# A change to a kernel

A Trainium2 kernel in raw Bass. Each change is traced through the code before it is run; then its result is given, and at the end why.

## The inputs

From the reference program:

~~~python
kernel_name = 'mk_flamingo_gated_d2_seqx_r8_c51c4e'
~~~

The reference program's inputs, by name, type and shape:

~~~text
x: float32 [8, 128, 512]
ctx_4096: float32 [8, 128, 512]
g_xattn: float32 [2]
g_ffn: float32 [2]
L0_xattn_Wq: float32 [512, 4096]
L0_xattn_Wk: float32 [512, 1024]
L0_xattn_Wv: float32 [512, 1024]
L0_xattn_Wo: float32 [4096, 512]
L0_xattn_q_norm_w: float32 [128]
L0_xattn_k_norm_w: float32 [128]
L0_ffn_A: float32 [8, 16, 512]
L0_ffn_B: float32 [8, 512, 16]
L0_ffn_Wr: float32 [8, 512]
L0_ffn_br: float32 [8]
L1_xattn_Wq: float32 [1536, 512]
L1_xattn_Wk: float32 [384, 512]
L1_xattn_Wv: float32 [384, 512]
L1_xattn_Wo: float32 [512, 1536]
L1_ffn_W_gate: float16 [1792, 512]
L1_ffn_W_up: float16 [1792, 512]
L1_ffn_W_down: float16 [512, 1792]
~~~

## The kernel

This version passes the check below. Parts that the changes do not touch are left out, as marked.

~~~python
from contextlib import ExitStack
import concourse.bass as bass
from concourse import mybir
F32 = mybir.dt.float32
F32R = mybir.dt.float32r
F16 = mybir.dt.float16
ALU = mybir.AluOpType
ACT = mybir.ActivationFunctionType
AX = mybir.AxisListType
P = 128
BATCH, SEQ, D = 8, 128, 512
KC = D // P
# ... lines 13 to 18 left out
QT_OPS = 5
# ... lines 20 to 44 left out
class AttentionSems:
    def __init__(self, sem, normed):
# ... lines 47 to 53 left out
        else:
            self.qcp_done, self.qt_done, self.qthi_done, self.qlo_done = (
                sem(n) for n in ("qcp_done", "qt_done", "qthi_done", "qlo_done"))
# ... lines 57 to 83 left out
        self.olo_done = sem("olo_done")
# ... lines 85 to 108 left out
def kv_tile(L, g, b):
    two, three = later(L, g, b, 2), later(L, g, b, 3)
    return three if three is not None and three[0] is L0 else two if two is not None and two[0] is L1 else None
# ... lines 112 to 126 left out
def q_low_written(g, b):
    if first_group(g, b):
        return b + 1
    return g * (NT // 2 * QT_OPS) + (NT - NT // 2 * QT_OPS + (b // 2 + 1) * QT_OPS)
# ... lines 131 to 142 left out
def beside(L, g, b):
    norm = lora = second = None
    if is_at(L, g, L0, 0) and b + EARLY + 2 < NT:
        norm = (0, b + EARLY + 2)
    if is_at(L, g, L0, L0.groups - 1) or is_at(L, g, L1, 0):
        n = b if L is L0 else NT + b
        norm, lora, second = ((1, n - 2) if 0 <= n - 2 < NT else None,
# ... lines 150 to 153 left out
    return norm, lora, second
def scales_ahead(L, g, b):
    return is_at(L, g, L0, L0.groups - 1) and b == NT - 4
def build(nc, a):
    with ExitStack() as ctx:
# ... lines 159 to 282 left out
        bank = [ctx.enter_context(nc.psum_tensor(f"bank{i}", [P, 512], F32)) for i in range(8)]
# ... lines 284 to 309 left out
        lora_rsum, lora_prob, lora_scaled, lora_turned = (
            sem(f"lora_{n}") for n in ("rsum", "prob", "scaled", "turned"))
# ... lines 312 to 319 left out
        def load_context(eng, t):
            src = a["ctx_t"].rearrange("(k p) n -> p k n", p=P)
            eng.dma_start(context_slot(t), src[:, :, t * P:(t + 1) * P]).then_inc(in_ctx[t % CS], 16)
# ... lines 323 to 355 left out
        def qT_moves(L):
            rest = P - L.hd
            first, last = chunks(bank[6][:, :], 2), bank[3][:, 0:2 * P]
            heads = [(slice(0, L.hd), slice(0, 2), first[0:L.hd].rearrange("p c (s q) -> p c s q", s=2)),
                     (slice(0, L.hd), slice(2, 3), last[0:L.hd].rearrange("p (c s q) -> p c s q", c=1, s=2))]
            for c, src in enumerate((first[L.hd:P, 0, :], first[L.hd:P, 1, :], last[L.hd:P, :])):
                heads.append((slice(rest * c, rest * (c + 1)), slice(L.oc, NH),
                              src.rearrange("p (c s q) -> p c s q", c=1, s=2)))
            return heads
# ... lines 365 to 372 left out
        def wait_prior(eng, L, g, b, pick, per):
            if not starts(g, b):
                eng.wait_ge(pick(attn[L.name]), count(g, b, per, 0))
            elif L is L1:
                eng.wait_ge(pick(attn[L0.name]), L0.tiles * per)
# ... lines 378 to 387 left out
        def _(sp):
# ... lines 389 to 407 left out
            for n, name in enumerate(("q_norm_w", "k_norm_w")):
                sp.dma_start((q_weight, k_weight)[n], a[name].partition_broadcast(P)).then_inc(in_small, 16)
            sp.dma_start(xt[:, EARLY:NB, :], x_src[:, EARLY:NB, :]).then_inc(in_x_rest, 16)
            for n, name in enumerate(("g_xattn", "g_ffn")):
# ... lines 412 to 460 left out
        def _(pe):
# ... lines 462 to 471 left out
            def tile_of(src, k, t):
                return at(src, slice(None), k, slice(t * P, (t + 1) * P))
# ... lines 474 to 476 left out
            def norm_turn(n, t):
                pe.wait_ge(norm[n].xn, t + 1)
                if n == 0 and t >= 2:
                    pe.wait_ge(norm[0].lo, 1 if t == 2 else t)
                if n == 3 and t >= 1 and t != NT - 2:
                    pe.wait_ge(norm[3].lo, t)
                b = bank[norm_bank(n, t)]
                for k in range(KC):
                    last = pe.transpose(b[:, k * P:(k + 1) * P], xn[xn_slot(n, t)][:, k * P:(k + 1) * P], ident[:, :])
                last.then_inc(norm[n].turned, 1)
            def kv_proj(L, g, b, sources=(0, 1)):
# ... lines 488 to 499 left out
                for i in sources:
                    src = (cT, xT)[i]
# ... lines 502 to 506 left out
                    for k in range(KC):
                        if tile == 0 and i == 0 and k % 2 == 0:
                            pe.wait_ge(s.wkv_lo, gb * 2 + (k // 2 + 1))
                        last = mm3(out, tile_of(src, k, tile), cols(wkv, k, L.kvw), start=k == 0, stop=k == KC - 1)
# ... lines 511 to 537 left out
            def q_turned(L, g, b, half):
                s = attn[L.name]
                gb, tile = g + b // NT, b % NT
                if half == 0:
                    pe.wait_ge(s.qlo_done, q_low_written(*earlier(L, g, b)[1:]))
# ... lines 543 to 571 left out
            def scores(L, g, b):
# ... lines 573 to 576 left out
                else:
                    pe.wait_ge(s.klo_done, count(g, b, 1, 1))
                    pe.wait_ge(s.qlo_done, q_low_written(g, b))
# ... lines 580 to 586 left out
            def values(L, g, b, second=None):
                s = attn[L.name]
                if second is not None:
                    pe.wait_ge(norm[2].lo, second + 1)
                for i in range(2):
                    pe.wait_ge(s.cast_done[i], count(g, b, 2, 2))
                if not starts(g, b):
                    pe.wait_ge(s.olo_done, count(g, b, L.op, 0))
                elif L is L1:
                    pe.wait_ge(attn[L0.name].olo_done, L0.tiles)
# ... lines 597 to 601 left out
            def project(L, g, b, beside_norm=None):
                s = attn[L.name]
                gb, tile = g + b // NT, b % NT
                pe.wait_ge(s.olo_done, count(g, b, L.op, L.op))
                if beside_norm is not None and norm_bank(*beside_norm) == 5:
                    pe.wait_ge(norm[beside_norm[0]].lo, beside_norm[1] + 1)
                if not starts(g, b):
                    pe.wait_ge(s.yadd_done, count(g, b, 1, 0))
                elif L is L1:
                    pe.wait_ge(attn[L0.name].yadd_done, L0.tiles)
                for c in range(L.oc):
                    if tile == 0:
                        pe.wait_ge(s.wo_lo, gb * L.oc + (c + 1))
                    last = mm3(bank[5][:, :], at(oT, slice(None), c, slice(None)),
                               at(wo, slice(None), c, slice(None)), start=c == 0, stop=c == L.oc - 1)
                last.then_inc(s.y_done, 1)
            def lora_project(t):
                pe.wait_ge(norm[1].lo, t + 1)
                if t >= 1:
                    pe.wait_ge(lora_added, t)
                pe.wait_ge(lw_lo, 2)
                for k in range(KC):
                    last = mm3(bank[2][:, 0:LW], tile_of(xT, k, t), at(lw, slice(None), k, slice(None)),
                               start=k == 0, stop=k == KC - 1)
                last.then_inc(lora_proj, 1)
            def lora_turn(t):
                pe.wait_ge(lora_scaled, t + 1)
                pe.transpose(bank[2][:, 0:P], lora_act[t % 2], ident[:, :]
                             ).then_inc(lora_turned, 1)
            def lora_project_out(t):
                pe.wait_ge(lora_lo, t + 1)
                mm3(bank[2][:, :], at(tT, slice(None), 0, slice(None)),
                    at(lb, slice(None), 0, slice(None)), start=True, stop=True).then_inc(lora_out, 1)
            def step(L, g, b):
                beside_norm, lora, second = beside(L, g, b)
                one, two, three, prev = (later(L, g, b, n) for n in (1, 2, 3, -1))
                kv = kv_tile(L, g, b)
                if kv is not None:
                    kv_proj(*kv)
                if lora is not None:
# ... lines 642 to 654 stand in the diff
                    q_turned(*two, 1)
                elif three is not None:
# ... lines 657 to 664 stand in the diff
                if two is not None and two[0] is L1 and three is None:
                    k_turn(*two)
# ... lines 667 to 675 stand in the diff
            awake(22)
            norm_turn(0, 0)
            norm_turn(0, 1)
            awake(10)
            q_proj(L0, 0, 0)
            kv_proj(L0, 0, 0)
            q_proj(L0, 0, 1)
            kv_proj(L0, 0, 1)
            norm_turn(0, 2)
            kv_proj(L0, 0, 2, (0,))
            scores(L0, 0, 0)
            kv_proj(L0, 0, 2, (1,))
            norm_turn(0, 3)
            q_proj(L0, 0, 2)
            def gate_up(n):
                half, m = divmod(n, MT)
                toks = slice(half * HALF, (half + 1) * HALF)
                if m < MS:
                    pe.wait_ge(ff_cast, 2 * m + 2)
                else:
                    pe.wait_ge(in_ff[2 if m < ML else 3], 48 if m < ML else 64)
                if n < 3:
                    if n > 0:
                        pe.wait_ge(ff_hidden, n)
                    banks = (bank[6], bank[7])
                else:
                    pe.wait_ge(ff_hidden, max(n - 1, 3))
                    banks = (bank[4 + n % 2], bank[6 + n % 2])
                if n == 3:
                    pe.wait_ge(attn[L1.name].yadd_done, L1.tiles)
                if n == 4:
                    pe.wait_ge(norm[3].lo, NT)
                for w, out, done in ((ff_w(0, m), banks[0], ff_gate), (ff_w(1, m), banks[1], ff_up)):
                    for k in range(KC):
                        for i, x_part in enumerate(xT):
                            last = pe.matmul(out[:, :], w[:, k, :], x_part[:, k, toks],
                                             start=k == 0 and i == 0, stop=k == KC - 1 and i == 1)
                    last.then_inc(done, 1)
            def down(n):
# ... lines 715 to 717 left out
                for i, ready in enumerate((ff_hi, ff_lo)):
# ... lines 719 to 736 left out
            norm_turn(3, NT - 4)
# ... lines 738 to 741 left out
            norm_turn(3, NT - 3)
# ... lines 743 to 748 left out
            norm_turn(3, NT - 2)
            gate_up(3)
            norm_turn(3, NT - 1)
# ... lines 752 to 757 left out
        def _(act):
            def copy(out, in_):
                return act.activation(out, in_, ACT.Copy)
            def norm_hi(n, t):
                act.wait_ge(norm[n].turned, t + 1)
                copy(xT[0][:, :, t * P:(t + 1) * P], chunks(bank[norm_bank(n, t)][:, :], KC)
                     ).then_inc(norm[n].hi, 1)
# ... lines 765 to 809 left out
            def qt_evac(L, g, b):
                s = attn[L.name]
                act.wait_ge(s.qt_done, count(g, b, 1, 1))
                copy(flat(qT[b % 2][0])[0:L.hd, :], bank[6][0:L.hd, :]).then_inc(s.qthi_done, 1)
            def qt_two_evac(L, g, b):
                s = attn[L.name]
                act.wait_ge(s.q_done, q_projected(g, b))
                for rows, heads, src in qT_moves(L):
                    copy(qT_two[rows, 0, heads], src).then_inc(s.qthi_done, 1)
# ... lines 819 to 833 left out
            def o_evac(L, g, b):
# ... lines 835 to 837 left out
                for rows, cs, prows, pcols in head_moves(L):
                    copy(oT[0][rows, cs, :], chunks(bank[4][prows, pcols], cs.stop - cs.start)
# ... lines 840 to 845 left out
            def q_hi(L, g, k):
                s = attn[L.name]
                act.wait_ge(s.in_q, g * 32 + 32)
                for out, in_ in zip(q_block(L, g, wq[0], k), raw_q_block(L, g, k)):
# ... lines 850 to 858 left out
            def lora_act_hi(t):
                act.wait_ge(lora_turned, t + 1)
                copy(tT[0][:, 0, :], bank[2][:, 0:P]).then_inc(lora_hi, 1)
# ... lines 862 to 866 left out
            def step(L, g, b):
                beside_norm, lora, second = beside(L, g, b)
                one, two, three = (later(L, g, b, n) for n in (1, 2, 3))
                kv = kv_tile(L, g, b)
                new_kv, new_q = new_weights(L, g, b)
                new_o = b == 1
                if b == 0 and is_at(L, g, L0, L0.groups - 1):
                    s = attn[L0.name]
                    act.wait_ge(s.wq_lo, L0.groups)
                    act.wait_ge(s.wq_lo_rest, L0.groups * 3)
                    act.dma_start(chunks(raw_q[:, 0:KC * LW], KC),
                                  a["lora_w"].rearrange("(k p) n -> p k n", p=P)).then_inc(in_lora, 16)
                    act.dma_start(raw_q[:, KC * LW:KC * LW + D], a["lora_b"]).then_inc(in_lora, 16)
                if new_o and L is L1:
                    wait_prior(act, L, g, 0, lambda s: s.y_done, 1)
                    o_hi(L, g, 0)
                if new_o:
                    o_hi(L, g, 1)
                if is_at(L, g, L0, L0.groups - 1) and b == 1:
                    lora_weight_hi()
                if kv is not None:
                    kv_evac(*kv)
                load_next(L, g, b)
                if lora is not None:
                    router_exp(lora)
                if new_kv is not None:
                    kv_hi(*new_kv, 0)
                if new_o and L is L0:
                    o_hi(L, g, 2)
                if new_o and is_at(L, g, L0, 0):
                    o_hi(L, g, 3)
                if new_o and L is L1:
                    o_hi(L, g, 2)
                if second is not None and lora is None:
                    norm_hi(2, second)
                if beside_norm is not None and beside_norm[0] == 0:
# ... lines 903 to 918 stand in the diff
                    probs_high(*one, 0)
                if three is not None and three[0] is L0:
                    if one is not None:
                        probs_high(*one, 1)
                    if new_o and not is_at(L, g, L0, 0):
                        o_hi(L, g, 3)
# ... lines 925 to 930 stand in the diff
                        q_hi(*new_q, 1)
                else:
                    if three is not None and by_rows(*three):
                        q_evac(*three)
                    if three is not None and two is not None and two[0] is L1:
# ... lines 936 to 943 stand in the diff
                if three is not None and three[0] is L0:
                    q_high(*three)
                if three is not None and three[0] is L1 and not by_rows(*three) and three[2] % 2:
                    qt_two_evac(*two)
                if new_q is not None and L is L1:
                    q_hi(*new_q, 3)
                    q_hi(*new_q, 0)
                    q_hi(*new_q, 1)
                    q_hi(*new_q, 2)
# ... lines 953 to 959 stand in the diff
                    q_hi(*new_q, 3)
            gate_src, up_src = (a[n].rearrange("(k p) n -> p k n", p=P) for n in ("gate_t", "up_t"))
            def load_staged(b):
                s = attn[L1.name]
                if b == 1:
                    act.wait_ge(s.wq_lo, q_blocks(L1, L1.groups - 1, 1, 1))
                    act.wait_ge(s.wq_lo_rest, q_blocks(L1, L1.groups - 1, 3, 3))
                    act.dma_start(staged[0][0], gate_src[:, :, 0:4 * P]).then_inc(in_ff[0], 16)
                if b == 2:
                    act.dma_start(staged[0][1], up_src[:, :, 0:4 * P]).then_inc(in_ff[0], 16)
                if b == 3:
                    act.wait_ge(s.wkv_lo, L1.groups * 2)
                    act.dma_start(staged[1][0], gate_src[:, :, 4 * P:6 * P]).then_inc(in_ff[0], 16)
                    act.dma_start(staged[1][1], up_src[:, :, 4 * P:6 * P]).then_inc(in_ff[0], 16)
                if b == 4:
                    act.wait_ge(s.wo_lo, L1.groups * L1.oc)
                    act.dma_start(staged[2][0], gate_src[:, :, 6 * P:MS * P]).then_inc(in_ff[0], 16)
                    act.dma_start(staged[2][1], up_src[:, :, 6 * P:MS * P]).then_inc(in_ff[0], 16)
            def load_next(L, g, b):
                s = attn[L.name]
                if not isinstance(g, int) or g < L.groups - 1:
                    nl, ng = L, g + 1
                elif L is L0:
                    nl, ng = L1, 0
                else:
                    load_staged(b)
                    return
                if b == 3 and nl is not L:
                    act.wait_ge(lw_lo, 2)
                    load_q(act, nl, ng, 0)
                if b == 3 or b == 2 and nl is L:
                    act.wait_ge(s.wq_lo, q_blocks(L, g, 1, 1))
                    act.wait_ge(s.wq_lo_rest, q_blocks(L, g, 3, 3))
                    load_q(act, nl, ng, b - 2)
                if b == 2:
                    if raw_kv_at(nl, ng) is not raw_kv:
# ... lines 996 to 1010 left out
            norm_hi(0, 0)
# ... lines 1012 to 1016 left out
            norm_hi(0, 1)
# ... lines 1018 to 1027 left out
            norm_hi(0, 2)
# ... lines 1029 to 1034 left out
            norm_hi(0, 3)
# ... lines 1036 to 1057 left out
            norm_hi(3, NT - 4)
# ... lines 1059 to 1061 left out
            norm_hi(3, NT - 3)
# ... lines 1063 to 1066 left out
            norm_hi(3, NT - 2)
            sigmoid(3)
            norm_hi(3, NT - 1)
# ... lines 1070 to 1074 left out
        def _(dve):
            def low(out, in_, hi):
                return dve.tensor_tensor(out, in_, hi.bitcast(F32), ALU.subtract)
            def norm_stats(n, t):
                if n == 0:
                    dve.wait_ge(in_x if t < EARLY else in_x_rest, 16 if t < NB else 32)
                elif n == 1:
                    dve.wait_ge(attn[L0.name].yadd_done, L0.tiles - NT + t + 1)
                elif n == 2:
                    dve.wait_ge(lora_added, t + 1)
                else:
                    dve.wait_ge(attn[L1.name].yadd_done, L1.tiles - NT + t + 1)
                dve.bn_stats(stats[:, 6 * t:6 * t + 6], xt[:, t, :]).then_inc(norm[n].stats, 1)
                dve.wait_ge(norm[n].stats, t + 1)
                dve.bn_aggr(moments[:, 2 * t:2 * t + 2], stats[:, 6 * t:6 * t + 6]).then_inc(norm[n].moments, 1)
            def norm_scale(n, t):
                dve.wait_ge(norm[n].rstd, t + 1)
                if n in (1, 2) and t >= 1:
                    dve.wait_ge(norm[n].turned, t)
                if n in (0, 3) and t >= 2:
                    dve.wait_ge(norm[n].turned, t - 1)
                dve.tensor_scalar(xn[xn_slot(n, t)], xt[:, t, :], moments[:, 2 * t:2 * t + 1], rstd[:, t:t + 1],
                                  ALU.subtract, ALU.mult).then_inc(norm[n].xn, 1)
            def norm_low(n, t):
                sl = slice(t * P, (t + 1) * P)
                dve.wait_ge(norm[n].hi, t + 1)
                low(xT[1][:, :, sl], chunks(bank[norm_bank(n, t)][:, :], KC), xT[0][:, :, sl]
                    ).then_inc(norm[n].lo, 1)
            def context_low(t):
                sl = slice(t * P, (t + 1) * P)
                dve.wait_ge(ctx_hi, t + 1)
                low(cT[1][:, :, sl], context_slot(t), cT[0][:, :, sl]).then_inc(ctx_lo, 1)
            def kv_low(L, g, b):
                s, hd = attn[L.name], L.hd
                dve.wait_ge(s.vhi_done, count(g, b, 1, 1))
                ps = kv_bank(L, g, b)
                vhi, vlo = v_parts(L, b)
                low(vlo, chunks(ps[:, 0:2 * L.kvw], 2)[:, :, hd:L.kvw], vhi).then_inc(s.vlo_done, 1)
                if L.normed:
                    dve.wait_ge(s.kr_done, count(g, b, 1, 1))
                for i in range(2):
                    out, k_rows = kn[:, i * hd:(i + 1) * hd], ps[:, i * L.kvw:i * L.kvw + hd]
                    if L.normed:
                        dve.scalar_tensor_tensor(out, k_rows, kr[:, 2 * (b % 2) + i:2 * (b % 2) + i + 1], k_weight,
                                                 ALU.mult, ALU.mult).then_inc(s.kn_done, 1)
                    else:
                        dve.tensor_scalar(out, k_rows, float(hd) ** -0.5, None, ALU.mult).then_inc(s.kn_done, 1)
            def k_low(L, g, b):
                s = attn[L.name]
                if L.normed:
                    dve.wait_ge(s.ka_done, count(g, b, 1, 1))
                    dve.tensor_tensor(k_piece[:, 1, :], kn, k_piece[:, 0, :], ALU.subtract).then_inc(s.kb_done, 1)
                else:
                    dve.wait_ge(s.khi_done, count(g, b, 1, 1))
                    hi, lo = (w[0:L.hd, 0, :] for w in kT[b % 2])
                    low(lo, bank[7][0:L.hd, 0:KV], hi).then_inc(s.klo_done, 1)
            def qt_low(L, g, b):
                s = attn[L.name]
                dve.wait_ge(s.qthi_done, count(g, b, 1, 1))
                low(flat(qT[b % 2][1])[0:L.hd, :], bank[6][0:L.hd, :], flat(qT[b % 2][0])[0:L.hd, :]
# ... lines 1135 to 1142 stand in the diff
                dve.wait_ge(s.qa_done, count(g, b, NH, NH))
                for h in range(NH):
                    r = NH * (b % 2) + h
                    dve.scalar_tensor_tensor(q_piece[:, 1, h, :], q_bank(L, g, b)[:, h * P:(h + 1) * P], rq[:, r:r + 1],
                                             q_piece[:, 0, h, :], ALU.mult, ALU.subtract).then_inc(s.qb_done, 1)
            def row_max(L, g, b, i):
                s = attn[L.name]
                dve.wait_ge(s.s_done, count(g, b, 2, i + 1))
                pr = slice(2 * i, 2 * i + 2)
                if L.normed:
                    dve.tensor_reduce(mx[:, pr], chunks(bank[i][:, :], 2), AX.X, ALU.max, negate=True
                                      ).then_inc(s.mx_done, 1)
                    dve.wait_ge(s.mx_done, count(g, b, 2, i + 1))
                    dve.tensor_scalar(nb[:, pr], mx[:, pr], w_max[:, 2:3], None, ALU.mult).then_inc(s.nb_done, 1)
                else:
                    dve.tensor_reduce(nb[:, pr], chunks(bank[i][:, :], 2), AX.X, ALU.max, negate=True
                                      ).then_inc(s.nb_done, 1)
            def rows_inverse(L, g, b, i):
                s = attn[L.name]
                pr = slice(2 * i, 2 * i + 2)
                dve.wait_ge(s.exp_done, count(g, b, NH, 2 * i + 2))
                dve.tensor_scalar(sums_in[:, pr], sums[:, pr], 1.0 / PSCALE, None, ALU.mult).then_inc(s.sc_done, 1)
                dve.wait_ge(s.sc_done, count(g, b, 2, i + 1))
                dve.reciprocal(rs[:, pr], sums_in[:, pr]).then_inc(s.rs_done, 1)
            def probs_low(L, g, b, i):
                s = attn[L.name]
                dve.wait_ge(s.rs_done, count(g, b, 2, i + 1))
                for h in range(2):
                    n = 2 * i + h
                    dve.wait_ge(s.pa_done, count(g, b, NH, n + 1))
                    dve.scalar_tensor_tensor(piece[:, i, 1, h, :], probs[:, n, :], rs[:, n:n + 1],
                                             piece[:, i, 0, h, :], ALU.mult, ALU.subtract).then_inc(s.pb_done, 1)
            def o_low(L, g, b):
                s = attn[L.name]
                for rows, cs, prows, pcols in head_moves(L):
                    dve.wait_ge(s.ohi_done, count(g, b, L.op, L.op))
                    low(oT[1][rows, cs, :], chunks(bank[4][prows, pcols], cs.stop - cs.start),
                        oT[0][rows, cs, :]).then_inc(s.olo_done, 1)
# ... lines 1181 to 1198 left out
                dve.tensor_tensor(lora_act[t % 2].rearrange("p (h r) -> p h r", h=EXPERTS),
                                  bank[2][:, 0:P].rearrange("p (h r) -> p h r", h=EXPERTS),
                                  l8.rearrange("p (h r) -> p h r", r=1).to_broadcast([P, EXPERTS, RANK]),
                                  ALU.mult).then_inc(lora_scaled, 1)
            def lora_low(t):
                dve.wait_ge(lora_hi, t + 1)
                low(tT[1][:, 0, :], bank[2][:, 0:P], tT[0][:, 0, :]).then_inc(lora_lo, 1)
            def lora_add(t):
                dve.wait_ge(lora_out, t + 1)
                dve.scalar_tensor_tensor(xt[:, t, :], bank[2][:, :], tg_lora[:, 0:1], xt[:, t, :],
                                         ALU.mult, ALU.add).then_inc(lora_added, 1)
            def kv_lo(L, g, i):
                s = attn[L.name]
                sl = slice(i * 2 * L.kvw, (i + 1) * 2 * L.kvw)
                dve.wait_ge(s.wkv_hi, g * 2 + (i + 1))
                low(flat(wkv[1])[:, sl], raw_kv_at(L, g)[:, sl], flat(wkv[0])[:, sl]).then_inc(s.wkv_lo, 1)
            def o_lo(L, g, c):
                s = attn[L.name]
                dve.wait_ge(s.wo_hi, g * L.oc + (c + 1))
                low(wo[1][:, c, :], rawo(L)[:, c, :], wo[0][:, c, :]).then_inc(s.wo_lo, 1)
            def q_lo(L, g, k):
                s = attn[L.name]
                dve.wait_ge(s.wq_hi, q_blocks(L, g, KC, q_block_place(L, g, k)))
                for out, in_, hi in zip(q_block(L, g, wq[1], k), raw_q_block(L, g, k), q_block(L, g, wq[0], k)):
                    low(out, in_, hi).then_inc(s.wq_lo_rest, 1)
            def step(L, g, b):
                beside_norm, lora, second = beside(L, g, b)
                one, two, three, prev = (later(L, g, b, n) for n in (1, 2, 3, -1))
                prior = earlier(L, g, b) or (L, g, b)
                kv = kv_tile(L, g, b)
                next_norm, _, next_second = beside(*one)
                ahead, scaled = scales_ahead(L, g, b), scales_ahead(*prior)
                new_kv, new_q = new_weights(L, g, b)
                new_kv = new_kv if new_kv is not None and new_kv[0] is L0 else None
                new_o = L is L0 and b == 1
                if new_o:
# ... lines 1235 to 1244 stand in the diff
                    norm_scale(*beside_norm)
                if one is not None and not (L is L0 and starts(g, b)):
                    row_max(*one, 0)
                    row_max(*one, 1)
                if lora is not None:
                    lora_scale(lora)
                if new_o:
                    o_lo(L, g, 2)
                if new_o and is_at(L, g, L0, 0):
                    o_lo(L, g, 3)
                if new_kv is not None:
# ... lines 1256 to 1265 stand in the diff
                    rows_inverse(*one, 0)
                if kv is not None and kv[0] is L0:
# ... lines 1268 to 1275 stand in the diff
                    probs_low(*one, 0)
                if three is not None and kv is not None and kv[0] is L1:
                    k_low(*kv)
                if one is not None:
                    probs_low(*one, 1)
                if three is None and kv is not None:
                    k_low(*kv)
                if new_o and not is_at(L, g, L0, 0):
                    o_lo(L, g, 3)
                if new_kv is not None:
# ... lines 1286 to 1296 stand in the diff
                if prev is not None:
                    y_add(*prev)
                if new_q is not None and L is L1:
# ... lines 1300 to 1313 stand in the diff
                    q_low(*three)
                if ahead:
                    q_lo(*new_q, 0)
                if three is not None and by_rows(*three):
# ... lines 1318 to 1326 stand in the diff
            s = attn[L0.name]
            norm_stats(0, 0)
            norm_stats(0, 1)
            norm_scale(0, 0)
            norm_scale(0, 1)
            q_lo(L0, 0, 0)
            norm_low(0, 0)
            q_lo(L0, 0, 1)
            q_lo(L0, 0, 2)
            kv_lo(L0, 0, 0)
            context_low(0)
            kv_lo(L0, 0, 1)
            norm_low(0, 1)
            dve.wait_ge(in_small, 80)
            dve.tensor_tensor(k_weight, q_weight, k_weight, ALU.mult).then_inc(scalars, 1)
            dve.wait_ge(scalars, 1)
            dve.scalar_tensor_tensor(q_weight, k_weight, -1.0, k_weight, ALU.mult, ALU.max).then_inc(scalars, 1)
            dve.wait_ge(scalars, 2)
            dve.tensor_reduce(w_max[:, 0:1], q_weight, AX.X, ALU.max).then_inc(scalars, 1)
            dve.wait_ge(scalars, 3)
            dve.tensor_scalar(w_max[:, 0:1], w_max[:, 0:1], 1e-30, None, ALU.max).then_inc(scalars, 1)
            dve.wait_ge(scalars, 4)
            dve.reciprocal(w_max[:, 1:2], w_max[:, 0:1]).then_inc(scalars, 1)
            dve.tensor_scalar(w_max[:, 2:3], w_max[:, 0:1], float(L0.hd) ** 0.5 / QSCALE / QSCALE, None, ALU.mult
                              ).then_inc(scalars, 1)
            dve.wait_ge(scalars, 6)
            dve.tensor_scalar(k_weight, k_weight, w_max[:, 1:2], QSCALE, ALU.mult, ALU.mult).then_inc(scalars, 1)
            dve.wait_ge(scalars, 7)
            context_low(1)
            norm_stats(0, 2)
            q_low(L0, 0, 0)
            kv_low(L0, 0, 0)
            norm_scale(0, 2)
            k_low(L0, 0, 0)
            norm_stats(0, 3)
            context_low(2)
            q_low(L0, 0, 1)
            norm_low(0, 2)
# ... lines 1365 to 1368 left out
            norm_scale(0, 3)
# ... lines 1370 to 1376 left out
            norm_low(0, 3)
            probs_low(L0, 0, 0, 1)
            norm_stats(0, EARLY + 2)
            context_low(EARLY + 2)
            norm_scale(0, EARLY + 2)
# ... lines 1382 to 1406 left out
            norm_scale(3, NT - 4)
# ... lines 1408 to 1416 left out
            norm_stats(3, NT - 3)
            norm_low(3, NT - 4)
            hidden_lo(0)
            o_low(L1, g, NT - 2)
            norm_scale(3, NT - 3)
            gated(1)
            hide(1)
            norm_low(3, NT - 3)
            hidden_lo(1)
            y_add(L1, g, NT - 2)
            norm_stats(3, NT - 2)
            o_low(L1, g, NT - 1)
            norm_scale(3, NT - 2)
# ... lines 1430 to 1433 left out
            norm_stats(3, NT - 1)
            norm_low(3, NT - 2)
            norm_scale(3, NT - 1)
            gated(3)
            hide(3)
            norm_low(3, NT - 1)
# ... lines 1440 to 1450 left out
        def _(pool):
            def norm_rstd(n, t):
                pool.wait_ge(norm[n].moments, t + 1)
                pool.tensor_scalar(var_e[:, t:t + 1], moments[:, 2 * t + 1:2 * t + 2], LN_EPS, None, ALU.add
                                   ).then_inc(norm[n].vareps, 1)
                pool.wait_ge(norm[n].vareps, t + 1)
                pool.tensor_tensor(rstd[:, t:t + 1], var_e[:, t:t + 1], half_neg[:, 0:1], ALU.pow
                                   ).then_inc(norm[n].rstd, 1)
# ... lines 1459 to 1465 left out
            def q_lo(L, g, k):
                s = attn[L.name]
                pool.wait_ge(s.wq_hi, q_blocks(L, g, KC, q_block_place(L, g, k)))
                for out, in_, hi in zip(q_block(L, g, wq[1], k), raw_q_block(L, g, k), q_block(L, g, wq[0], k)):
# ... lines 1470 to 1489 left out
                s = attn[L.name]
                c = slice(NH * (b % 2), NH * (b % 2) + NH)
                pool.wait_ge(s.qsq_done, count(g, b, NH, NH))
                pool.tensor_scalar(qvar[:, c], qsum[:, c], QSCALE ** -2, RMS_EPS * L0.hd * QSCALE ** -2, ALU.mult,
                                   ALU.add).then_inc(s.qvar_done, 1)
                pool.wait_ge(s.qvar_done, count(g, b, 1, 1))
                pool.tensor_tensor(rq[:, c], qvar[:, c], half_neg[:, 0:NH], ALU.pow).then_inc(s.rq_done, 1)
            def cast_q(L, g, b):
                s = attn[L.name]
                n = g * NT + b
                pool.wait_ge(s.qturned, 16 * (n + 1))
                if n >= 2:
                    pool.wait_ge(s.s_done, 2 * (n - 1))
                for c in range(2):
                    pool.tensor_copy(qT[n % 2][c], q_turned[:, c * NH:(c + 1) * NH, :]).then_inc(s.qcast_done, 1)
            def cast_k(L, g, b):
                s = attn[L.name]
                n = g * NT + b
                pool.wait_ge(s.kturned, 16 * (n + 1))
                if n >= 2:
                    pool.wait_ge(s.s_done, 2 * (n - 1))
                for c in range(2):
                    pool.tensor_copy(kT[n % 2][c][:, 0, :], k_turned[:, 2 * c:2 * c + 2, :].rearrange("p n q -> p (n q)")
                                     ).then_inc(s.kcast_done, 1)
            def lora_weight_lo():
                for i, (at, w, n) in enumerate(((0, lw, KC * LW), (KC * LW, lb, D))):
                    pool.wait_ge(lw_hi, i + 1)
                    part_low(flat(w[1]), raw_q[:, at:at + n], flat(w[0])).then_inc(lw_lo, 1)
            def step(L, g, b):
                beside_norm, lora, second = beside(L, g, b)
                one, two, three = (later(L, g, b, n) for n in (1, 2, 3))
                prior = earlier(L, g, b) or (L, g, b)
                kv = kv_tile(L, g, b)
                new_kv, new_q = new_weights(L, g, b)
                new_kv = new_kv if new_kv is not None and new_kv[0] is L1 else None
                new_o = L is L1 and b == 1
# ... lines 1526 to 1538 stand in the diff
                    cast_k(*two)
                    cast_q(*two)
                load_down_first(L, g, b)
                if is_at(L, g, L1, L1.groups - 1) and b == NT - 3:
                    pool.wait_ge(in_ff[0], 96)
                    pool.wait_ge(attn[L1.name].kv_done, L1.tiles)
                    for m in range(4):
                        cast_ff(m)
                if new_kv is not None:
                    kv_lo(*new_kv, 0)
                    kv_lo(*new_kv, 1)
                if new_o:
                    for c in range(early_o, L.oc):
                        o_lo(L, g, c)
                if is_at(L, g, L0, L0.groups - 1) and b == 2:
                    lora_weight_lo()
                if three is not None and three[0] is L0:
                    q_norm(*three)
# ... lines 1557 to 1563 stand in the diff
                    q_lo(*new_q, 3)
# ... lines 1565 to 1571 stand in the diff
            def load_down_first(L, g, b):
                if is_at(L, g, L1, 1) and b in (3, 4):
                    pool.wait_ge(lora_added, NT)
                    m = slice(2 * (b - 3), 2 * (b - 3) + 2)
                    pool.dma_start(down_first[:, m, :], down_src[:, m, :]).then_inc(in_ff[1], 16)
            def cast_ff(m):
                group, at = ((0, m) if m < 4 else (1, m - 4) if m < 6 else (2, m - 6))
                for which in range(2):
                    pool.tensor_copy(ff_chunk[m][which], staged[group][which][:, :, at * P:(at + 1) * P]
                                     ).then_inc(ff_cast, 1)
            down_src = a["down_t"].rearrange("(m p) n -> p m n", p=P)
            pool.memset(ident[:, :], 0.0).then_inc(consts, 1)
            pool.memset(half_neg[:, :], -0.5).then_inc(consts, 1)
            pool.memset(hd_eps[:, :], RMS_EPS * L0.hd).then_inc(consts, 1)
            pool.wait_ge(consts, 3)
            pool.affine_select(out=ident[:, :], in_=ident[:, :], compare_op=ALU.not_equal, fill=1.0, base=0,
                               pattern=[[-1, P]], channel_multiplier=1).then_inc(consts, 1)
            pool.wait_ge(consts, 4)
            norm_rstd(0, 0)
            norm_rstd(0, 1)
            q_lo(L0, 0, 3)
            q_norm(L0, 0, 0)
            k_norm(L0, 0, 0)
            norm_rstd(0, 2)
            q_norm(L0, 0, 1)
            cast_q(L0, 0, 0)
            cast_k(L0, 0, 0)
            norm_rstd(0, 3)
            k_norm(L0, 0, 1)
            cast_q(L0, 0, 1)
            cast_k(L0, 0, 1)
            norm_rstd(0, EARLY + 2)
            k_norm(L0, 0, 2)
            q_norm(L0, 0, 2)
            cast_probs(L0, 0, 0, 0)
            for L in (L0, L1):
                for g in range(L.groups):
# ... lines 1609 to 1614 left out
            norm_rstd(3, NT - 3)
# ... lines 1616 to 1623 left out
            norm_rstd(3, NT - 2)
            norm_rstd(3, NT - 1)
# ... lines 1626 to 1665 left out
~~~

## The check

Each version is built for the chip and then run in the instruction-level simulator with its race detector on. The run must end, and the outputs must be finite and agree with the reference within bounds. A version can fail by a data race, a semaphore race, a deadlock, NaN or inf, wrong values, a read of memory that it has not written, or a refusal by the build. The simulator fills memory that was never written with NaN and refuses most reads of bytes that still belong to an earlier tile.

## Change 1, to the kernel above

~~~diff
--- before.py
+++ after.py
@@ -642,13 +642,13 @@
                     lora_project(lora)
                 if one is not None:
                     scores(*one)
-                if second is not None:
-                    wait_prior(pe, L, g, b, lambda s: s.olo_done, prev[0].op)
-                    norm_turn(2, second)
                 if beside_norm is not None and beside_norm[0] <= 1:
                     if beside_norm[0] == 1:
                         wait_prior(pe, *prev, lambda s: s.yadd_done, 1)
                     norm_turn(*beside_norm)
+                if second is not None:
+                    wait_prior(pe, L, g, b, lambda s: s.olo_done, prev[0].op)
+                    norm_turn(2, second)
                 if three is not None and (three[0] is L0 or by_rows(*three)):
                     q_proj(*three)
                 elif three is not None and three[2] % 2:
@@ -657,8 +657,6 @@
                     q_turned(*three, 0)
                 if two is not None and two[0] is L1 and three is not None:
                     k_turn(*two)
-                if lora is not None:
-                    lora_turn(lora)
                 if starts(g, b) and L is L0:
                     pe.wait_ge(attn[L.name].qb_done, 3 * NH)
                 values(L, g, b, second)
@@ -667,9 +665,11 @@
                 if beside_norm is not None and beside_norm[0] > 1:
                     norm_turn(*beside_norm)
                 if lora is not None:
-                    lora_project_out(lora)
+                    lora_turn(lora)
                 if prev is not None:
                     project(*prev, beside_norm)
+                if lora is not None:
+                    lora_project_out(lora)
                 if three is not None and by_rows(*three):
                     q_turn(*three)
             pe.wait_ge(consts, 4)
@@ -903,16 +903,14 @@
                     norm_hi(*beside_norm)
                 if one is not None:
                     exps(*one, 0)
+                if beside_norm is not None and beside_norm[0] == 1:
+                    norm_hi(*beside_norm)
                 if second is not None and lora is not None:
                     norm_hi(2, second)
-                if beside_norm is not None and beside_norm[0] == 1:
-                    norm_hi(*beside_norm)
                 if new_kv is not None and new_kv[0] is L1:
                     kv_hi(*new_kv, 1)
                 if one is not None:
                     exps(*one, 1)
-                if lora is not None:
-                    lora_act_hi(lora)
                 if is_at(L, g, L0, 0) and b + EARLY + 3 < NT:
                     context_hi(b + EARLY + 3)
                 if one is not None:
@@ -925,6 +923,8 @@
                     if new_kv is not None:
                         kv_hi(*new_kv, 1)
                     k_high(*kv)
+                    if lora is not None:
+                        lora_act_hi(lora)
                     q_squares(*three)
                     if new_q is not None:
                         q_hi(*new_q, 0)
@@ -936,8 +936,12 @@
                         k_evac(*two)
                     if one is not None:
                         probs_high(*one, 1)
+                    if lora is not None:
+                        lora_act_hi(lora)
                     if three is None and two is not None:
                         k_evac(*two)
+                if beside_norm is not None and beside_norm[0] > 1 and three is None:
+                    norm_hi(*beside_norm)
                 if L is L0 and b == 0:
                     wait_prior(act, L, g, 0, lambda s: s.y_done, 1)
                     o_hi(L, g, 0)
@@ -953,7 +957,7 @@
                 if three is not None and by_rows(*three):
                     qt_evac(*three)
                 o_evac(L, g, b)
-                if beside_norm is not None and beside_norm[0] > 1:
+                if beside_norm is not None and beside_norm[0] > 1 and three is not None:
                     norm_hi(*beside_norm)
                 if new_q is not None and L is L0:
                     q_hi(*new_q, 2)
@@ -1135,8 +1139,8 @@
                     ).then_inc(s.qlo_done, 1)
             def qt_two_low(L, g, b):
                 s = attn[L.name]
-                dve.wait_ge(s.qthi_done, q_low_written(g, b))
-                for rows, heads, src in qT_moves(L):
+                for left, (rows, heads, src) in zip((4, 3, 1, 1, 0), qT_moves(L)):
+                    dve.wait_ge(s.qthi_done, q_low_written(g, b) - left)
                     low(qT_two[rows, 1, heads], src, qT_two[rows, 0, heads]).then_inc(s.qlo_done, 1)
             def q_low(L, g, b):
                 s = attn[L.name]
@@ -1235,10 +1239,10 @@
                     o_lo(L, g, 1)
                 if lora is not None:
                     router_logits(lora)
+                if beside_norm is not None and beside_norm[0] == 1 and not scaled:
+                    norm_scale(*beside_norm)
                 if second is not None and not scaled:
                     norm_scale(2, second)
-                if beside_norm is not None and beside_norm[0] == 1 and not scaled:
-                    norm_scale(*beside_norm)
                 if kv is not None and kv[0] is L1:
                     kv_low(*kv)
                 if beside_norm is not None and beside_norm[0] > 1 and three is None:
@@ -1256,10 +1260,10 @@
                     kv_lo(*new_kv, 0)
                 if beside_norm is not None and beside_norm[0] > 1 and three is not None:
                     norm_scale(*beside_norm)
+                if beside_norm is not None and beside_norm[0] <= 1:
+                    norm_low(*beside_norm)
                 if second is not None:
                     norm_low(2, second)
-                if beside_norm is not None and beside_norm[0] <= 1:
-                    norm_low(*beside_norm)
                 if next_norm is not None and next_norm[0] == 0:
                     norm_stats(*next_norm)
                 if one is not None:
@@ -1268,8 +1272,6 @@
                     kv_low(*kv)
                 if one is not None:
                     rows_inverse(*one, 1)
-                if lora is not None:
-                    lora_low(lora)
                 if is_at(L, g, L0, 0) and b + EARLY + 3 < NT:
                     context_low(b + EARLY + 3)
                 if one is not None:
@@ -1286,11 +1288,10 @@
                     kv_lo(*new_kv, 1)
                 if kv is not None and kv[0] is L0:
                     k_low(*kv)
+                if lora is not None:
+                    lora_low(lora)
                 if three is not None and three[0] is L1 and not by_rows(*three) and three[2] % 2:
                     qt_two_low(*two)
-                if lora is not None:
-                    lora_add(lora)
-                    norm_stats(2, lora)
                 if new_q is not None and L is L1:
                     q_lo(*new_q, 0)
                     q_lo(*new_q, 1)
@@ -1300,14 +1301,17 @@
                     q_lo(*new_q, 2)
                 if next_norm is not None and next_norm[0] > 0:
                     norm_stats(*next_norm)
+                if lora is not None:
+                    lora_add(lora)
+                    norm_stats(2, lora)
                 if next_norm is not None and next_norm[0] == 0:
                     norm_scale(*next_norm)
                 if L is L0 and b == 0:
                     o_lo(L, g, 0)
                 if ahead:
                     o_low(L, g, b)
+                    norm_scale(*next_norm)
                     norm_scale(2, next_second)
-                    norm_scale(*next_norm)
                 if new_q is not None and L is L0 and not ahead:
                     q_lo(*new_q, 0)
                 if three is not None and three[0] is L0:
@@ -1318,9 +1322,11 @@
                     qt_low(*three)
                 if new_q is not None and L is L0:
                     q_lo(*new_q, 1)
+                if beside_norm is not None and beside_norm[0] > 1 and three is None:
+                    norm_low(*beside_norm)
                 if not ahead:
                     o_low(L, g, b)
-                if beside_norm is not None and beside_norm[0] > 1:
+                if beside_norm is not None and beside_norm[0] > 1 and three is not None:
                     norm_low(*beside_norm)
                 if new_q is not None and L is L0:
                     q_lo(*new_q, 2)
@@ -1526,13 +1532,15 @@
                 early_o = 2 if new_o and not is_at(L, g, L1, 0) else 0
                 next_norm, _, next_second = beside(*one)
                 ahead = scales_ahead(L, g, b)
+                if beside_norm is not None and beside_norm[0] == 1 and not scales_ahead(*prior):
+                    norm_rstd(*beside_norm)
                 if second is not None and not scales_ahead(*prior):
                     norm_rstd(2, second)
-                if beside_norm is not None and beside_norm[0] > 0 and not scales_ahead(*prior):
-                    norm_rstd(*beside_norm)
                 for c in range(early_o):
                     o_lo(L, g, c)
                 cast_probs(L, g, b, 1)
+                if beside_norm is not None and beside_norm[0] == 3:
+                    norm_rstd(*beside_norm)
                 if kv is not None and kv[0] is L0:
                     k_norm(*kv)
                 if two is not None and two[0] is L0:
@@ -1557,7 +1565,7 @@
                 if next_norm is not None and next_norm[0] == 0:
                     norm_rstd(*next_norm)
                 if ahead:
-                    norm_rstd(2, next_second)
+                    norm_rstd(*next_norm)
                 if one is not None and is_at(L, g, L1, L1.groups - 1) and b == NT - 3:
                     norm_rstd(3, NT - 4)
                 if new_q is not None and L is L1:
@@ -1565,7 +1573,7 @@
                 if one is not None:
                     cast_probs(*one, 0)
                 if ahead:
-                    norm_rstd(*next_norm)
+                    norm_rstd(2, next_second)
                 if new_q is not None and L is L0:
                     q_lo(*new_q, 3)
             gate_src, up_src = (a[n].rearrange("(k p) n -> p k n", p=P) for n in ("gate_t", "up_t"))
~~~

### Trace

1. Hunks in order.
- PE `step`: `norm_turn(*beside_norm)` for norms 0/1 goes before `norm_turn(2, second)`.
- PE: `lora_turn` (bank 2) moves behind `values`; `lora_project_out` (bank 2) moves behind `project(*prev)`.
- ACT: `norm_hi` 1 before 2. `lora_act_hi` goes later, after `k_high` in the L0 branch and after `probs_high(*one, 1)` in the other. Norm 3's `norm_hi` goes before `o_evac` when `three is None`.
- DVE `qt_two_low`: one wait becomes five, with `left` = 4, 3, 1, 1, 0 on `qthi_done`; banks 6 and 3, `qT_two`.
- DVE `step`: `norm_scale` and `norm_low` 1 before 2; `lora_low` behind `k_low`; `lora_add` and `norm_stats(2, lora)` behind `y_add(*prev)` and `norm_stats(*next_norm)`; the `ahead` scales swap; norm 3's `norm_low` goes before `o_low` when `three is None`.
- Pool: `norm_rstd` 1 before 2, norm 3's behind `cast_probs(L, g, b, 1)`, and the `ahead` pair swaps.

2. `qt_two_low` counts. `qT_moves` yields five entries, and `QT_OPS = 5`. ACT runs them in order, each adding 1 to `qthi_done`. With NT = SEQ-independent BATCH-like count 8 assumed only for an example, g=1, b=0 gives 8 + 5 = 13; the waits are 9, 10, 12, 12, 13. The five increments end at 9, 10, 11, 12, 13. Does a DVE operation read a `qT_two[rows, 0, heads]` not yet written? Entry 0 needs 9, entry 1 needs 10, entry 2 needs 11 and has 12, entry 3 needs 12, entry 4 needs 13. Each need is covered. The general form is total−4 to total, so the example's NT does not matter.

3. `qt_two_low` banks. Can DVE now read a bank and quadrant that ACT is still reading? The Trainium skill's PSUM page says that ACT and DVE reads of one bank × 32-partition quadrant collide, while different quadrants of one bank do not. Entries 2 to 4 place `rest`-row pieces at `rest * c` for c up to 2, which fits hd = 96, rest = 32 (the definition is left out). Sources: e0 bank 6 rows 0:96; e1 bank 3 rows 0:96; e2 and e3 bank 6 rows 96:128; e4 bank 3 rows 96:128.
- DVE e0 may meet ACT e1 to e4: only other banks or quadrant 3.
- DVE e1 may meet ACT e2 to e4: bank 6, or bank 3 quadrant 3.
- DVE e2 starts after ACT e3 is done, since its wait leaves 1, so it can meet only ACT e4 in bank 3.
- DVE e4 waits for all five.
The value 1 for e2, instead of 2, is what keeps it off ACT e3 in bank 6 quadrant 3.

4. `qT_two` WAR against the PE. ACT writes it under its unchanged waits. DVE writes half 1, which the PE reads as the low part. Could the earlier start overtake the reader of half 1? `qthi_done` at its first new value comes after ACT has passed `s.q_done`, and that wait precedes all five copies, so the old wait gave no further PE ordering.

5. lora chain in bank 2, one step with tile t. PE: `lora_project(t)` waits `lora_added` t; DVE `lora_scale` follows; `lora_turn` waits `lora_scaled` t+1; `lora_act_hi` waits `lora_turned` t+1; `lora_low` waits `lora_hi`; `lora_project_out` waits `lora_lo`; `lora_add` waits `lora_out`. All the waits moved with their bodies. `lora_turn` overwrites `bank[2][:, 0:P]` after `lora_scaled`, and `lora_project_out` overwrites it after `lora_low` has read it.

6. Could `tT` be overwritten early? `lora_act_hi(t+1)` waits for `lora_turned` t+2, from a PE transpose issued after `lora_project_out(t)`. The tensor page states that matmuls complete in program order. `lora_project(t+1)` also waits `lora_added` t+1, which needs `lora_out`. `lora_act[t % 2]` is rewritten at t+2, behind the same chain.

7. Cycle hunt, L0 branch. PE `values` needs `cast_done` from pool's early `cast_probs`, `olo_done` of the previous tile and `norm[2].lo`; DVE issues `norm_low(2, second)` well before `lora_low`. So `lora_turn` is reached. ACT comes to `lora_act_hi` after `k_high(*kv)`, which needs DVE `kv_low` and pool `k_norm`, neither of which waits for this step's `lora_turn`. DVE `k_low(*kv)` waits `ka_done` from `k_high`, ahead of `lora_act_hi`. Then `lora_low` runs. No cycle.

8. Cycle through `project`. `lora_project_out` stands behind `project(*prev)`, which waits `norm[1].lo` (DVE `norm_low(1)`, early) and the `yadd_done` of an earlier step. DVE `y_add(*prev)` needs `project`, not `lora_out`, and comes before `lora_add`. Had `lora_add` stayed in front the order would still resolve; here both queues agree: project/y_add, then out/lora_add.

9. L1, b = 1: `project` of L1 tile 0 waits `wo_lo`, by pool `o_lo`, which follows ACT `o_hi(L, g, 0..2)`. ACT issues those before `lora_act_hi`, and the printed pool work before `o_lo` has no lora wait beyond the prior step's moments. In the else branch `k_evac(*two)` needs `k_turn`, which PE issues before `values`; no dependence on lora there.

10. Norm swaps. Norm 1: pool rstd, DVE scale, PE turn, ACT hi, DVE low all come before norm 2's. ACT's `norm_hi(2, second)` with `lora is None` still stands before norm 1's; would both be live with PE reversed? Even then PE issues both turns without needing either `hi`, so only delay follows. PE takes `olo_done` and `yadd_done` waits with their own blocks, banks 4 and 5.

11. `ahead`, b = NT − 4: DVE does `norm_stats(*next_norm)`, `lora_add`, `norm_stats(2, lora)`, `o_low`, scale 1, scale 2. Pool does rstd 1, `cast_probs(*one, 0)`, rstd 2. Every moment is made before DVE's first wait on `rstd`; `cast_probs` needs `probs_low(*one, 0)`, already issued. The next step skips both through `scaled` and `scales_ahead(*prior)`.

12. Pool condition `> 0` became `== 1` and `== 3`. Is a `beside_norm` of 2 lost? Norm 2's `norm_rstd` is issued only through `second` and `next_second` in all printed calls; the end of `beside` is left out. Norm 3's rstd behind `cast_probs(L, g, b, 1)` waits for the prior step's `pb_done`, while DVE's `norm_scale(3)` may stall until it comes; no loop.

13. Norm 3, `three is None`: PE `norm_turn` comes after `values` and waits `norm[3].lo` of the prior tile. ACT `norm_hi` before `o_evac` needs only that turn. DVE `norm_low` is after `y_add(*prev)`, as it was, so `project` meets the same wait order. `o_low` follows `o_evac` with nothing circular. The two conditions split on `three`, so each call runs exactly once.

14. `xt` and `stats`: `lora_add(t)` touches tile t, `y_add(*prev)` another tile; `norm_stats(2, lora)` waits `lora_added`. `load_down_first` still waits `lora_added` NT. Whether later kv work uses bank 2 is left out.

15. Weighing. All moved blocks keep their own semaphores, each consumer still has its producer issued in a resolvable order, and no new operand form appears. The riskiest new access is DVE reading bank 6 or 3 during ACT's copies; `zip((4, 3, 1, 1, 0), qT_moves(L))` closes it by quadrant. Left-out bank maps remain a small doubt. The forecast is a pass.

Verdict before the run: it passes the check (chance of passing: 87 in 100).

### Result

The version passed the check. It also gave the right result on a Trainium2 chip.

## Why change 1 passed

A near version failed with a data race:

~~~text
PsumBankConflict: PSUM bank conflict (core 0): DVE READ(bank6) and the earlier Activation READ(bank6) both use PSUM bank 6, partitions 96-127, and nothing orders them: the earlier instruction is Activation instruction #1667 and engine DVE is only synchronized with Activation instructions through #1666.
Prior Instruction I-7861 : ACT Activation out=[dt.float32r@split_set+1223040:[[37376, 32], [1024, 2], [1, 128]]] in=[dt.float32@bank6_set+49408:[[512, 32], [1, 256]], 0, 1, 0] func=ActivationFunctionType.Copy  update:S[c_qthi_done]++1
[cut]
~~~

From that version to this one:

~~~diff
--- before.py
+++ after.py
@@ -1140,6 +1140,6 @@
             def qt_two_low(L, g, b):
                 s = attn[L.name]
-                for n, (rows, heads, src) in enumerate(qT_moves(L)):
-                    dve.wait_ge(s.qthi_done, q_low_written(g, b) - (QT_OPS - 1 - n))
+                for left, (rows, heads, src) in zip((4, 3, 1, 1, 0), qT_moves(L)):
+                    dve.wait_ge(s.qthi_done, q_low_written(g, b) - left)
                     low(qT_two[rows, 1, heads], src, qT_two[rows, 0, heads]).then_inc(s.qlo_done, 1)
             def q_low(L, g, b):
~~~

The riskiest edit is `qt_two_low`, where DVE starts `low` while ACT still copies the same `qT_moves` sources. The waits are the total minus 4, 3, 1, 1 and 0. Each covers its own copy, so the data is always ready.

The deciding rule is the PSUM page's: two engines may not access one bank and 32-partition quadrant at once, read against read included; different quadrants are safe. `first[L.hd:P, 0, :]` and `first[L.hd:P, 1, :]` are the third and fourth entries, both in bank 6, last quadrant.

The near version used `QT_OPS - 1 - n`, so the third entry left 2. Its message shows ACT #1667 reading bank 6 from partition 96, column 256 (49408 = 96 × 512 + 256), writing `qT_two` from partition 32: the fourth copy. DVE was synchronized only through #1666, the third copy. The printed part of the message does not name the DVE instruction, but it must be the third `low`: only the third and fourth read bank 6 from partition 96, and the fourth waits for #1667.

The value 1 in `zip((4, 3, 1, 1, 0), qT_moves(L))` holds that read until the fourth copy is done. The copy still running can then only be the fifth, in bank 3. The first two `low` calls use rows below `L.hd` and share no quadrant with the later copies. By the PSUM page the near version's pair could also collide on a chip, if the two reads overlapped in time; that version was not run there. This one gave the right result there.

The trace in hindsight. The forecast was right. Step 3 decided it: it paired the first three DVE reads with the ACT copies that could still run, and named 1 instead of 2 on the third entry as what avoids the bank 6 clash. Step 9 is too broad on one point: where `three is None`, the printed `step` issues `k_turn(*two)` after `values`, not before it. It still stands before the moved `lora_turn`, so the conclusion holds. 

Step 2's example recounts to 13, with waits 9, 10, 12, 12, 13. Step 3 assumed 96 and 32 rows; the message's row offsets confirm both. Step 10's banks 4 and 5, step 12's claim about norm 2 and step 14's note on bank 2 rest on left-out lines. The pass settles these doubts only for this version: the simulator found no conflict or deadlock in it.

To carry over. When one wait for a group of PSUM copies is split into per-copy waits, check each early read for its data and also against every copy still running in the same bank and 32-partition quadrant, even where both only read.
